# First hand-synchronised Bass version of the whole layer: causal decayed attention plus ternary/4-bit feed-forward, batch loop on all five engines

A Trainium2 kernel in raw Bass, reviewed for correctness before it was run.

## The reference

~~~python
import numpy as np
import jax
import jax.numpy as jnp
def _softmax(x, axis=-1):
    return jax.nn.softmax(x, axis=axis)
def _gelu(x):
    return jax.nn.gelu(x, approximate=True)
def _silu(x):
    return jax.nn.silu(x)
def _sigmoid(x):
    return jax.nn.sigmoid(x)
def _layernorm(x, axis=-1, eps=1e-05):
    m = jnp.mean(x, axis=axis, keepdims=True)
    v = jnp.var(x, axis=axis, keepdims=True)
    return (x - m) / jnp.sqrt(v + eps)
def _scatter_add(tgt, idx, src, axis=0):
    return tgt.at[idx].add(src)
def _segment_sum(src, seg, n):
    return jax.ops.segment_sum(src, seg, n)
kernel_name = 'mk_sandwich_d1_jaxref_r2_320b6b'
def setup_inputs(seed: int=0):
    np.random.seed(seed)
    _w = jnp.asarray
    def _L0_attn_setup():
        import jax, jax.numpy as jnp
        import numpy as np
        D_MODEL = 512
        NUM_HEADS = 16
        HEAD_DIM = D_MODEL // NUM_HEADS
        ALPHA = 1.0
        key = jax.random.key(seed)
        ks = jax.random.split(key, 9)
        B, T, D = (2, 1024, D_MODEL)
        s = 1.0 / np.sqrt(D)
        inp = {'x': jax.random.normal(ks[0], (B, T, D), dtype=jnp.float32), 'Wq': jax.random.uniform(ks[1], (D, D), jnp.float32, -s, s), 'bq': jax.random.uniform(ks[2], (D,), jnp.float32, -s, s), 'Wk': jax.random.uniform(ks[3], (D, D), jnp.float32, -s, s), 'bk': jax.random.uniform(ks[4], (D,), jnp.float32, -s, s), 'Wv': jax.random.uniform(ks[5], (D, D), jnp.float32, -s, s), 'bv': jax.random.uniform(ks[6], (D,), jnp.float32, -s, s), 'Wo': jax.random.uniform(ks[7], (D, D), jnp.float32, -s, s), 'bo': jax.random.uniform(ks[8], (D,), jnp.float32, -s, s)}
        return inp
    _L0_attn_in = _L0_attn_setup()
    def _L0_ffn_setup():
        import jax, jax.numpy as jnp
        import numpy as np
        IN_FEATURES = 512
        ACT_BITS = 4
        def _hadamard(size: int) -> np.ndarray:
            h = np.array([[1.0]], dtype=np.float64)
            while h.shape[0] < size:
                h = np.block([[h, h], [h, -h]])
            return (h / np.sqrt(size)).astype(np.float32)
        def _quantize_activations(x, bits=ACT_BITS):
            pos = 2 ** (bits - 1) - 1
            neg = 2 ** (bits - 1)
            scale = jnp.clip(jnp.max(jnp.abs(jax.lax.stop_gradient(x)), axis=-1, keepdims=True), 1e-05) / pos
            q = jnp.clip(jnp.round(x / scale), -neg, pos) * scale
            return x + jax.lax.stop_gradient(q - x)
        def _ternary_quantize_ste(w):
            scale = jnp.clip(jnp.mean(jnp.abs(jax.lax.stop_gradient(w)), axis=1, keepdims=True), 1e-05)
            n = w / scale
            tern = jnp.where(n > 0.5, 1.0, jnp.where(n < -0.5, -1.0, 0.0))
            q = tern * scale
            return w + jax.lax.stop_gradient(q - w)
        key = jax.random.key(seed)
        k1, k2 = jax.random.split(key)
        x = jax.random.normal(k1, (8, 4096, IN_FEATURES), dtype=jnp.float32)
        bound = 1.0 / np.sqrt(IN_FEATURES)
        weight = jax.random.uniform(k2, (512, IN_FEATURES), dtype=jnp.float32, minval=-bound, maxval=bound)
        return {'x': x, 'weight': weight}
    _L0_ffn_in = _L0_ffn_setup()
    _d = {'L0_attn_x': _L0_attn_in['x'], 'L0_attn_Wq': _L0_attn_in['Wq'], 'L0_attn_bq': _L0_attn_in['bq'], 'L0_attn_Wk': _L0_attn_in['Wk'], 'L0_attn_bk': _L0_attn_in['bk'], 'L0_attn_Wv': _L0_attn_in['Wv'], 'L0_attn_bv': _L0_attn_in['bv'], 'L0_attn_Wo': _L0_attn_in['Wo'], 'L0_attn_bo': _L0_attn_in['bo'], 'L0_ffn_weight': _L0_ffn_in['weight']}
    _x0 = _d['L0_attn_x']
    _d['L0_attn_x'] = jax.random.normal(jax.random.fold_in(jax.random.key(seed), 1), (8, 1024, 512), dtype=_x0.dtype)
    del _x0
    return _d
def reference(L0_attn_x, L0_attn_Wq, L0_attn_bq, L0_attn_Wk, L0_attn_bk, L0_attn_Wv, L0_attn_bv, L0_attn_Wo, L0_attn_bo, L0_ffn_weight):
    def _L0_attn_ref(x, Wq, bq, Wk, bk, Wv, bv, Wo, bo):
        import jax, jax.numpy as jnp
        import numpy as np
        D_MODEL = 512
        NUM_HEADS = 16
        HEAD_DIM = D_MODEL // NUM_HEADS
        ALPHA = 1.0
        B, T, D = x.shape
        H, hd = (NUM_HEADS, HEAD_DIM)
        def split_heads(y):
            return y.reshape(B, T, H, hd).transpose(0, 2, 1, 3)
        Q = split_heads(x @ Wq.T + bq)
        K = split_heads(x @ Wk.T + bk)
        V = split_heads(x @ Wv.T + bv)
        scores = jnp.einsum('bhid,bhjd->bhij', Q, K) / jnp.sqrt(jnp.float32(hd))
        t = jnp.arange(T)
        delta = t[:, None] - t[None, :]
        causal_mask = delta < 0
        decay = jnp.where(causal_mask, 0.0, -delta.astype(jnp.float32) ** ALPHA)
        scores = jnp.where(causal_mask, -jnp.inf, scores) + decay
        attn = jax.nn.softmax(scores, axis=-1)
        out = jnp.einsum('bhij,bhjd->bhid', attn, V)
        out = out.transpose(0, 2, 1, 3).reshape(B, T, D)
        return out @ Wo.T + bo
    def _L0_ffn_ref(x, weight):
        import jax, jax.numpy as jnp
        import numpy as np
        IN_FEATURES = 512
        ACT_BITS = 4
        def _hadamard(size: int) -> np.ndarray:
            h = np.array([[1.0]], dtype=np.float64)
            while h.shape[0] < size:
                h = np.block([[h, h], [h, -h]])
            return (h / np.sqrt(size)).astype(np.float32)
        def _quantize_activations(x, bits=ACT_BITS):
            pos = 2 ** (bits - 1) - 1
            neg = 2 ** (bits - 1)
            scale = jnp.clip(jnp.max(jnp.abs(jax.lax.stop_gradient(x)), axis=-1, keepdims=True), 1e-05) / pos
            q = jnp.clip(jnp.round(x / scale), -neg, pos) * scale
            return x + jax.lax.stop_gradient(q - x)
        def _ternary_quantize_ste(w):
            scale = jnp.clip(jnp.mean(jnp.abs(jax.lax.stop_gradient(w)), axis=1, keepdims=True), 1e-05)
            n = w / scale
            tern = jnp.where(n > 0.5, 1.0, jnp.where(n < -0.5, -1.0, 0.0))
            q = tern * scale
            return w + jax.lax.stop_gradient(q - w)
        H = jnp.asarray(_hadamard(IN_FEATURES))
        xh = x @ H
        xq = _quantize_activations(xh)
        wq = _ternary_quantize_ste(weight)
        return jnp.einsum('bsi,oi->bso', xq, wq)
    x = L0_attn_x
    x = x + _layernorm(_L0_attn_ref(_layernorm(x, axis=-1), L0_attn_Wq, L0_attn_bq, L0_attn_Wk, L0_attn_bk, L0_attn_Wv, L0_attn_bv, L0_attn_Wo, L0_attn_bo), axis=-1)
    x = x + _layernorm(_L0_ffn_ref(_layernorm(x, axis=-1), L0_ffn_weight), axis=-1)
    return x
_drawn_inputs = setup_inputs
def setup_inputs(seed=0):
    import zlib
    import numpy as np
    out = dict(_drawn_inputs(seed))
    spreads = {}
    factors = {}
    for name, (base, spread) in spreads.items():
        noise = np.random.default_rng([zlib.crc32(name.encode()), seed]).standard_normal(out[name].shape)
        drawn = base * np.exp(spread * noise) if base else spread * noise
        out[name] = jnp.asarray(drawn.astype(out[name].dtype))
    for name, factor in factors.items():
        out[name] = (out[name] * factor).astype(out[name].dtype)
    return out
~~~

## The kernel

A first version; none has passed the check yet.

The kernel runs layernorm, 16-head attention with causal linear decay, the residual, then a Hadamard, 4-bit activation and ternary-weight feed-forward with its own layernorm and residual, one batch per trip of a hardware loop. Scores are computed once by rows to find each row's maximum, then again transposed, with decay and maximum added by a three-row matmul and the mask by an identity matmul, so that the exponentials feed the value product without transposes. Projections, transposes and feed-forward products share four PSUM banks as a ring of 72 numbered jobs per batch, each evacuated by ScalarE or VectorE. All ordering is by counting semaphores that are never cleared, with waits offset by the batch index.

~~~python
from contextlib import ExitStack
import concourse.bass as bass
from concourse import mybir
P = 128
B, T, D = 8, 1024, 512
NH, HD = 16, 32
TT = T // P
KC = D // P
HALF = T // 2
EPS = 1e-5
QMAX = 7.0
ROUND = 1.5 * 2.0 ** 23
SCALE = float(HD) ** -0.5
HAD = float(D) ** -0.5
LOW = -3.0e38
ALU = mybir.AluOpType
ACT = mybir.ActivationFunctionType
F32 = mybir.dt.float32
BF16 = mybir.dt.bfloat16
AX_X = mybir.AxisListType.X
def halves(lo, hi):
    return [(a, b) for a, b in ((lo, min(hi, HALF)), (max(lo, HALF), hi)) if a < b]
def general_path(nc, x, wqT, wkT, wvT, woT, bq, bk, bv, bo, wff, hadamard, identity, decay, maskT, rank3, out):
    with ExitStack() as ctx:
        def sb(name, shape, dt):
            return ctx.enter_context(nc.sbuf_tensor("g_" + name, shape, dt))
        def sem(name):
            return ctx.enter_context(nc.semaphore("g_" + name))
        bank = ctx.enter_context(nc.psum_tensor("g_bank", [P, 2 * T], F32))
        headout = ctx.enter_context(nc.psum_tensor("g_headout", [P, T], F32))
        sums = ctx.enter_context(nc.psum_tensor("g_sums", [P, T], F32))
        w_sb = {n: sb("w" + n, [P, KC, D], F32) for n in "qkvo"}
        had = sb("had", [P, KC, D], F32)
        ident = sb("ident", [P, P], F32)
        identb = sb("identb", [P, P], BF16)
        ones = sb("ones", [P, P], F32)
        decay_sb = sb("decay", [P, T], F32)
        maskT_sb = sb("maskT", [P, P], F32)
        key_rows = sb("key_rows", [P, T], F32)
        query_rows = sb("query_rows", [P, T], F32)
        bqk = sb("bqk", [P, 2, KC], F32)
        bqs = sb("bqs", [P, KC], F32)
        bv_bc = sb("bv_bc", [P, D], F32)
        bo_bc = sb("bo_bc", [P, D], F32)
        ffscale_bc = sb("ffscale_bc", [P, D], F32)
        tern = sb("tern", [P, KC, D], BF16)
        ternT = sb("ternT", [P, KC, D], BF16)
        ffcol = sb("ffcol", [P, 4, KC], F32)
        X = sb("X", [P, TT, D], F32)
        Y = sb("Y", [P, TT, D], F32)
        xT = sb("xT", [P, KC, T], F32)
        QT = sb("QT", [P, KC, T], F32)
        KT = sb("KT", [P, KC, T], F32)
        V = sb("V", [P, TT, D], F32)
        OT = sb("OT", [P, KC, T], F32)
        PT = sb("PT", [P, 2, T], F32)
        recip = sb("recip", [P, T], F32)
        norm = sb("norm", [P, 2, D], F32)
        q16 = V[:, 0:TT // 2, :].bitcast(BF16).rearrange("p a n -> p (a n)").rearrange("p (t n) -> p t n", n=D)
        qT = OT[:, 0:KC // 2, :].bitcast(BF16).rearrange("p a n -> p (a n)").rearrange("p (c n) -> p c n", n=T)
        bnst = sb("bnst", [P, TT, 6], F32)
        mv = sb("mv", [P, TT, 2], F32)
        veps = sb("veps", [P, TT], F32)
        rstd = sb("rstd", [P, TT], F32)
        minus_half = sb("minus_half", [P, TT], F32)
        rowmax = sb("rowmax", [P, 2, TT], F32)
        amax = sb("amax", [P, TT], F32)
        qscale = sb("qscale", [P, TT], F32)
        qinv = sb("qinv", [P, TT], F32)
        qscale2 = sb("qscale2", [P, TT], F32)
        consts_in = sem("consts_in")
        ffw_in = sem("ffw_in")
        pool_consts = sem("pool_consts")
        identb_made = sem("identb_made")
        ff_sums = sem("ff_sums")
        ff_step = sem("ff_step")
        tern_turned = sem("tern_turned")
        tern_kept = sem("tern_kept")
        ffscale_spread = sem("ffscale_spread")
        ffscale_kept = sem("ffscale_kept")
        bqs_made = sem("bqs_made")
        x_in = sem("x_in")
        out_done = sem("out_done")
        final = sem("final")
        stats = sem("stats")
        veps_done = sem("veps_done")
        rstd_done = sem("rstd_done")
        normed = sem("normed")
        filled = sem("filled")
        act_kept = sem("act_kept")
        dve_kept = sem("dve_kept")
        scored = sem("scored")
        max_found = sem("max_found")
        max_turned = sem("max_turned")
        max_row = sem("max_row")
        keyed = sem("keyed")
        expd = sem("expd")
        pv_done = sem("pv_done")
        recip_done = sem("recip_done")
        head_done = sem("head_done")
        dve_step = sem("dve_step")
        dve_waited = sem("dve_waited")
        jobs = ([("turn1", "act")] * TT + [("qk", "act")] * (2 * KC * 2) + [("v", "dve")] * TT
                + [("y", "dve")] * TT + [("turn2", "act")] * TT + [("h", "dve")] * TT
                + [("turnq", "act")] * TT + [("f", "dve")] * TT)
        JOBS = len(jobs)
        KEPT = {e: sum(1 for _, k in jobs if k == e) for e in ("act", "dve")}
        kept_sem = {"act": act_kept, "dve": dve_kept}
        first = {}
        for n, (name, _) in enumerate(jobs):
            first.setdefault(name, n)
        def kept_by(n):
            e = jobs[n][1]
            return e, sum(1 for _, k in jobs[:n + 1] if k == e)
        def slot(n):
            return bank[:, (n % 4) * D:(n % 4 + 1) * D]
        block = ctx.enter_context(nc.Block())
        @block.sync
        def _(sp):
            n = 0
            for name, src in (("q", wqT), ("k", wkT), ("v", wvT), ("o", woT)):
                sp.dma_start(w_sb[name][:], src.rearrange("(c p) n -> p c n", p=P)).then_inc(consts_in, 16)
            sp.dma_start(had[:], hadamard.rearrange("(c p) n -> p c n", p=P)).then_inc(consts_in, 16)
            sp.dma_start(ident[:], identity).then_inc(consts_in, 16)
            sp.dma_start(decay_sb[:], decay).then_inc(consts_in, 16)
            sp.dma_start(maskT_sb[:], maskT).then_inc(consts_in, 16)
            sp.dma_start(key_rows[:], rank3[0]).then_inc(consts_in, 16)
            sp.dma_start(query_rows[:], rank3[1]).then_inc(consts_in, 16)
            with nc.allow_non_contiguous_dma(reason="two bias columns of 2 KiB"):
                sp.dma_start(bqk[:, 0, :], bq.rearrange("(c p) -> p c", p=P)).then_inc(consts_in, 16)
                sp.dma_start(bqk[:, 1, :], bk.rearrange("(c p) -> p c", p=P)).then_inc(consts_in, 16)
            sp.dma_start(bv_bc[:], bv.partition_broadcast(P)).then_inc(consts_in, 16)
            sp.dma_start(bo_bc[:], bo.partition_broadcast(P)).then_inc(consts_in, 16)
            sp.dma_start(Y[:, 0:KC, :], wff.rearrange("(c p) n -> p c n", p=P)).then_inc(ffw_in, 16)
            with sp.Fori(0, B) as b:
                sp.wait_ge(final, b * TT)
                sp.dma_start(X[:], x[bass.ds(b, 1)].rearrange("a (t p) n -> p (a t) n", p=P)).then_inc(x_in, 16)
                for t in range(TT):
                    sp.wait_ge(final, b * TT + (t + 1))
                    sp.dma_start(out[bass.ds(b, 1), t * P:(t + 1) * P, :].rearrange("a p n -> p (a n)"),
                                 Y[:, t, :]).then_inc(out_done, 16)
            sp.wait_ge(out_done, 16 * TT * B)
        CONSTS = 16 * 14
        @block.gpsimd
        def _(pool):
            nc.gpsimd.memset(ones[:], 1.0).then_inc(pool_consts, 1)
            nc.gpsimd.memset(minus_half[:], -0.5).then_inc(pool_consts, 1)
            pool.wait_ge(pool_consts, 2)
            with pool.Fori(0, B) as b:
                for n in range(1, 5):
                    pool.wait_ge(veps_done, b * 4 + n)
                    nc.gpsimd.tensor_tensor(rstd[:], veps[:], minus_half[:], ALU.pow).then_inc(rstd_done, 1)
        @block.scalar
        def _(act):
            act.wait_ge(consts_in, CONSTS)
            act.wait_ge(ffw_in, 16)
            nc.scalar.activation(bqs[:], bqk[:, 0, :], ACT.Copy, scale=SCALE).then_inc(bqs_made, 1)
            nc.scalar.activation(identb[:], ident[:], ACT.Copy).then_inc(identb_made, 1)
            for c in range(KC):
                if c >= 2:
                    act.wait_ge(ff_sums, c - 1)
                nc.scalar.activation(PT[:, c % 2, 0:D], Y[:, c, :], ACT.Abs,
                                     accum_out=ffcol[:, 0, c:c + 1]).then_inc(ff_sums, 1)
            for c in range(KC):
                act.wait_ge(tern_turned, c + 1)
                nc.scalar.activation(ternT[:, c, :], bank[:, c * D:c * D + D // 2].bitcast(BF16),
                                     ACT.Copy).then_inc(tern_kept, 1)
            act.wait_ge(ffscale_spread, 1)
            nc.scalar.activation(ffscale_bc[:], headout[:, 0:D], ACT.Copy).then_inc(ffscale_kept, 1)
            act.wait_ge(bqs_made, 1)
            with act.Fori(0, B) as b:
                def keep(n, dst, src, func=ACT.Copy, **kw):
                    act.wait_ge(filled, b * JOBS + (n + 1))
                    nc.scalar.activation(dst, src, func, **kw).then_inc(act_kept, 1)
                for t in range(TT):
                    n = first["turn1"] + t
                    keep(n, xT[:, :, t * P:(t + 1) * P], slot(n).rearrange("p (c n) -> p c n", c=KC))
                for m in range(2):
                    for c in range(KC):
                        for half in range(2):
                            n = first["qk"] + (m * KC + c) * 2 + half
                            keep(n, (QT, KT)[m][:, c, half * HALF:(half + 1) * HALF], slot(n), ACT.Identity,
                                 bias=(bqs[:, c:c + 1] if m == 0 else bqk[:, 1, c:c + 1]),
                                 scale=(SCALE if m == 0 else 1.0))
                for h in range(NH):
                    act.wait_ge(max_turned, b * NH + (h + 1))
                    r = h % 4
                    nc.scalar.activation(query_rows[r * HD:r * HD + 1, :], sums[0:1, :], ACT.Copy,
                                         scale=-1.0).then_inc(max_row, 1)
                    for J in range(TT):
                        n = h * TT + J
                        act.wait_ge(keyed, b * NH * TT + (n + 1))
                        if h or J >= 2:
                            act.wait_ge(pv_done, b * NH * TT + (n - 1))
                        else:
                            act.wait_ge(pv_done, b * NH * TT)
                        nc.scalar.activation(PT[:, J % 2, J * P:T], bank[:, (J % 2) * T + J * P:(J % 2 + 1) * T],
                                             ACT.Exp).then_inc(expd, 1)
                for t in range(TT):
                    n = first["turn2"] + t
                    keep(n, xT[:, :, t * P:(t + 1) * P], slot(n).rearrange("p (c n) -> p c n", c=KC))
                for t in range(TT):
                    n = first["turnq"] + t
                    keep(n, qT[:, :, t * P:(t + 1) * P],
                         slot(n)[:, 0:D // 2].bitcast(BF16).rearrange("p (c n) -> p c n", c=KC))
        @block.vector
        def _(dve):
            nstep = [0]
            def link(ins):
                nstep[0] += 1
                ins.then_inc(ff_step, 1)
                dve.wait_ge(ff_step, nstep[0])
            dve.wait_ge(consts_in, CONSTS)
            dve.wait_ge(ffw_in, 16)
            dve.wait_ge(ff_sums, KC)
            link(nc.vector.tensor_scalar(ffcol[:, 1, :], ffcol[:, 0, :], 1.0 / D, 1e-5, ALU.mult, ALU.max))
            link(nc.vector.tensor_scalar(ffcol[:, 2, :], ffcol[:, 1, :], 0.5, None, ALU.mult))
            link(nc.vector.tensor_scalar(ffcol[:, 3, :], ffcol[:, 1, :], -0.5, None, ALU.mult))
            for c in range(KC):
                link(nc.vector.tensor_scalar(V[:, c, :], Y[:, c, :], ffcol[:, 3, c:c + 1], None, ALU.is_lt))
                link(nc.vector.scalar_tensor_tensor(tern[:, c, :], Y[:, c, :], ffcol[:, 2, c:c + 1], V[:, c, :],
                                                    ALU.is_gt, ALU.subtract))
            for c in range(KC):
                link(nc.vector.tensor_scalar(V[:, KC, c * P:(c + 1) * P], ident[:], ffcol[:, 1, c:c + 1],
                                             None, ALU.mult))
            with dve.Fori(0, B) as b:
                STEPS = 4 * (2 * TT) + 2 * TT + 6 * TT + 3 + TT
                step = [0]
                def note(ins):
                    step[0] += 1
                    ins.then_inc(dve_step, 1)
                def settled():
                    dve.wait_ge(dve_step, b * STEPS + step[0])
                def take_wait():
                    dve.sem_inc(dve_waited, 1)
                def statistics(src):
                    for t in range(TT):
                        note(nc.vector.bn_stats(bnst[:, t, :], src[:, t, :]))
                    settled()
                    take_wait()
                    for t in range(TT):
                        note(nc.vector.bn_aggr(mv[:, t, :], bnst[:, t, :]))
                    settled()
                def rstd_of(n):
                    nc.vector.tensor_scalar(veps[:], mv[:, :, 1], EPS, None, ALU.add).then_inc(veps_done, 1)
                    dve.wait_ge(rstd_done, b * 4 + n)
                def turn_in(stage, base):
                    for t in range(TT):
                        if t >= 2:
                            dve.wait_ge(filled, b * JOBS + (first[stage] + t - 1))
                        nc.vector.tensor_scalar(norm[:, t % 2, :], X[:, t, :], mv[:, t, 0:1], rstd[:, t:t + 1],
                                                ALU.subtract, ALU.mult).then_inc(normed, 1)
                dve.wait_ge(x_in, b * 16 + 16)
                statistics(X)
                rstd_of(1)
                turn_in("turn1", 0)
                for t in range(TT):
                    n = first["v"] + t
                    dve.wait_ge(filled, b * JOBS + (n + 1))
                    nc.vector.tensor_tensor(V[:, t, :], slot(n), bv_bc[:], ALU.add).then_inc(dve_kept, 1)
                for h in range(NH):
                    g, r = divmod(h, 4)
                    rows = slice(r * HD, (r + 1) * HD)
                    for I in range(TT):
                        n = h * TT + I
                        W = (I + 1) * P
                        s = bank[:, (I % 2) * T:(I % 2) * T + W]
                        dve.wait_ge(scored, b * NH * TT + (n + 1))
                        if h >= 2:
                            dve.wait_ge(max_turned, b * NH + (h - 1))
                        dst = Y[:, 2 * (I % 4):2 * (I % 4) + 2, :].rearrange("p a n -> p (a n)")[:, 0:W]
                        if h == 0 and I < 4:
                            dve.wait_ge(out_done, b * 16 * TT)
                        else:
                            dve.wait_ge(max_found, b * NH * TT + (max(n - 3, 0)))
                        take_wait()
                        nc.vector.tensor_tensor_reduce(out=dst, in0=s, in1=decay_sb[:, T - W:T], scale=1.0,
                                                       scalar=LOW, op0=ALU.add, op1=ALU.max,
                                                       accum_out=rowmax[:, h % 2, I:I + 1]).then_inc(max_found, 1)
                    dve.wait_ge(pv_done, b * NH * TT + (h + 1) * TT)
                    nc.vector.reciprocal(recip[rows, :], sums[rows, :]).then_inc(recip_done, 1)
                    dve.wait_ge(recip_done, b * NH + (h + 1))
                    nc.vector.tensor_tensor(OT[rows, g, :], headout[rows, :], recip[rows, :],
                                            ALU.mult).then_inc(head_done, 1)
                dve.wait_ge(max_found, b * NH * TT + NH * TT)
                for t in range(TT):
                    n = first["y"] + t
                    dve.wait_ge(filled, b * JOBS + (n + 1))
                    nc.vector.tensor_tensor(Y[:, t, :], slot(n), bo_bc[:], ALU.add).then_inc(dve_kept, 1)
                dve.wait_ge(dve_kept, b * KEPT["dve"] + kept_by(first["y"] + TT - 1)[1])
                statistics(Y)
                rstd_of(2)
                for t in range(TT):
                    note(nc.vector.tensor_scalar(Y[:, t, :], Y[:, t, :], mv[:, t, 0:1], rstd[:, t:t + 1],
                                                 ALU.subtract, ALU.mult))
                settled()
                for t in range(TT):
                    note(nc.vector.tensor_tensor(X[:, t, :], X[:, t, :], Y[:, t, :], ALU.add))
                settled()
                statistics(X)
                rstd_of(3)
                turn_in("turn2", 0)
                for t in range(TT):
                    n = first["h"] + t
                    dve.wait_ge(filled, b * JOBS + (n + 1))
                    col = slice(t, t + 1)
                    note(nc.vector.tensor_reduce(amax[:, col], slot(n), AX_X, ALU.max,
                                                 apply_absolute_value=True))
                    settled()
                    note(nc.vector.tensor_scalar(amax[:, col], amax[:, col], HAD, 1e-5, ALU.mult, ALU.max))
                    settled()
                    note(nc.vector.tensor_scalar(qscale[:, col], amax[:, col], 1.0 / QMAX, None, ALU.mult))
                    settled()
                    note(nc.vector.reciprocal(qinv[:, col], qscale[:, col]))
                    settled()
                    note(nc.vector.tensor_scalar(qinv[:, col], qinv[:, col], HAD, None, ALU.mult))
                    settled()
                    note(nc.vector.tensor_scalar(norm[:, t % 2, :], slot(n), qinv[:, col], ROUND,
                                                 ALU.mult, ALU.add))
                    settled()
                    nc.vector.tensor_scalar(q16[:, t, :], norm[:, t % 2, :], ROUND, QMAX,
                                            ALU.subtract, ALU.min).then_inc(dve_kept, 1)
                note(nc.vector.tensor_tensor(qscale2[:], qscale[:], qscale[:], ALU.mult))
                dve.wait_ge(dve_kept, b * KEPT["dve"] + kept_by(first["h"] + TT - 1)[1])
                for t in range(TT):
                    n = first["f"] + t
                    dve.wait_ge(filled, b * JOBS + (n + 1))
                    nc.vector.tensor_tensor(Y[:, t, :], slot(n), ffscale_bc[:], ALU.mult).then_inc(dve_kept, 1)
                dve.wait_ge(dve_kept, b * KEPT["dve"] + KEPT["dve"])
                statistics(Y)
                note(nc.vector.tensor_tensor(mv[:, :, 1], mv[:, :, 1], qscale2[:], ALU.mult))
                settled()
                rstd_of(4)
                note(nc.vector.tensor_tensor(qinv[:], rstd[:], qscale[:], ALU.mult))
                settled()
                for t in range(TT):
                    note(nc.vector.tensor_scalar(Y[:, t, :], Y[:, t, :], mv[:, t, 0:1], qinv[:, t:t + 1],
                                                 ALU.subtract, ALU.mult))
                settled()
                for t in range(TT):
                    nc.vector.tensor_tensor(Y[:, t, :], Y[:, t, :], X[:, t, :], ALU.add).then_inc(final, 1)
                dve.wait_ge(final, b * TT + TT)
                assert step[0] == STEPS, (step[0], STEPS)
        @block.tensor
        def _(pe):
            pe.wait_ge(pool_consts, 1)
            pe.wait_ge(consts_in, CONSTS)
            pe.wait_ge(identb_made, 1)
            for k in range(KC):
                for c in range(KC):
                    pe.wait_ge(ff_step, 3 + 2 * (c + 1))
                    mm = pe.transpose(bank[:, k * D:k * D + D // 2].bitcast(BF16)[:, c * P:(c + 1) * P],
                                      tern[:, c, k * P:(k + 1) * P], identb[:])
                mm.then_inc(tern_turned, 1)
            pe.wait_ge(ff_step, 3 + 3 * KC)
            for c in range(KC):
                mm = pe.matmul(headout[:, c * P:(c + 1) * P], ones[:], V[:, KC, c * P:(c + 1) * P],
                               start=True, stop=True)
            mm.then_inc(ffscale_spread, 1)
            pe.wait_ge(tern_kept, KC)
            pe.wait_ge(ffscale_kept, 1)
            with pe.Fori(0, B) as b:
                def claim(n):
                    if n >= 4:
                        e, k = kept_by(n - 4)
                        pe.wait_ge(kept_sem[e], b * KEPT[e] + k)
                    else:
                        e = jobs[JOBS - 4 + n][1]
                        pe.wait_ge(kept_sem[e], b * KEPT[e])
                def product(n, lhs, rhs):
                    claim(n)
                    for k in range(KC):
                        mm = pe.matmul(slot(n), lhs(k), rhs(k), start=(k == 0), stop=(k == KC - 1))
                    mm.then_inc(filled, 1)
                def turn(stage, done, per, src, depth, idn, view):
                    for t in range(TT):
                        n = first[stage] + t
                        claim(n)
                        pe.wait_ge(done, b * per[0] + per[1] + (t + 1))
                        for k in range(KC):
                            mm = pe.transpose(view(slot(n))[:, k * P:(k + 1) * P],
                                              src[:, t % depth, k * P:(k + 1) * P], idn[:])
                        mm.then_inc(filled, 1)
                whole = lambda s: s
                turn("turn1", normed, (2 * TT, 0), norm, 2, ident, whole)
                pe.wait_ge(act_kept, b * KEPT["act"] + TT)
                for m in range(2):
                    for c in range(KC):
                        for half in range(2):
                            product(first["qk"] + (m * KC + c) * 2 + half,
                                    lambda k: w_sb["qk"[m]][:, k, c * P:(c + 1) * P],
                                    lambda k: xT[:, k, half * HALF:(half + 1) * HALF])
                for t in range(TT):
                    product(first["v"] + t, lambda k: xT[:, k, t * P:(t + 1) * P],
                            lambda k: w_sb["v"][:, k, :])
                pe.wait_ge(act_kept, b * KEPT["act"] + kept_by(first["v"] - 1)[1])
                pe.wait_ge(dve_kept, b * KEPT["dve"] + kept_by(first["v"] + TT - 1)[1])
                for h in range(NH):
                    g, r = divmod(h, 4)
                    rows = slice(r * HD, (r + 1) * HD)
                    for I in range(TT):
                        n = h * TT + I
                        if I >= 2:
                            pe.wait_ge(max_found, b * NH * TT + (n - 1))
                        elif h:
                            pe.wait_ge(expd, b * NH * TT + (h * TT - 1 + I))
                        for lo, hi in halves(0, (I + 1) * P):
                            mm = pe.matmul(bank[:, (I % 2) * T + lo:(I % 2) * T + hi],
                                           QT[rows, g, I * P:(I + 1) * P], KT[rows, g, lo:hi],
                                           start=True, stop=True)
                        mm.then_inc(scored, 1)
                    pe.wait_ge(max_found, b * NH * TT + (h + 1) * TT)
                    if h:
                        pe.wait_ge(head_done, b * NH + h)
                    for I in range(TT):
                        mm = pe.transpose(sums[0:1, I * P:(I + 1) * P], rowmax[:, h % 2, I:I + 1], ident[:])
                    mm.then_inc(max_turned, 1)
                    pe.wait_ge(max_row, b * NH + (h + 1))
                    def weigh(J):
                        n = h * TT + J
                        pe.wait_ge(expd, b * NH * TT + (n + 1))
                        for lo, hi in halves(J * P, T):
                            pe.matmul(headout[rows, lo:hi], V[:, J, h * HD:(h + 1) * HD], PT[:, J % 2, lo:hi],
                                      start=(J == 0), stop=(J == TT - 1), skip_group_check=True)
                            mm = pe.matmul(sums[rows, lo:hi], ones[:, 0:HD], PT[:, J % 2, lo:hi],
                                           start=(J == 0), stop=(J == TT - 1), skip_group_check=True)
                        mm.then_inc(pv_done, 1)
                    for J in range(TT):
                        n = h * TT + J
                        if J >= 2:
                            pe.wait_ge(expd, b * NH * TT + (n - 1))
                        for lo, hi in halves(J * P, T):
                            dst = bank[:, (J % 2) * T + lo:(J % 2) * T + hi]
                            pe.matmul(dst, KT[rows, g, J * P:(J + 1) * P], QT[rows, g, lo:hi],
                                      start=True, stop=False)
                            mm = pe.matmul(dst, key_rows[r * HD:r * HD + 3, J * P:(J + 1) * P],
                                           query_rows[r * HD:r * HD + 3, lo:hi],
                                           start=False, stop=lo != J * P)
                            if lo == J * P:
                                mm = pe.matmul(dst[:, 0:P], ident[:], maskT_sb[:], start=False, stop=True)
                        mm.then_inc(keyed, 1)
                        if J >= 1:
                            weigh(J - 1)
                    weigh(TT - 1)
                pe.wait_ge(head_done, b * NH + NH)
                pe.wait_ge(expd, b * NH * TT + NH * TT)
                for t in range(TT):
                    product(first["y"] + t, lambda k: OT[:, k, t * P:(t + 1) * P],
                            lambda k: w_sb["o"][:, k, :])
                turn("turn2", normed, (2 * TT, TT), norm, 2, ident, whole)
                pe.wait_ge(act_kept, b * KEPT["act"] + kept_by(first["turn2"] + TT - 1)[1])
                for t in range(TT):
                    product(first["h"] + t, lambda k: xT[:, k, t * P:(t + 1) * P],
                            lambda k: had[:, k, :])
                before = kept_by(first["h"] - 1 - TT)[1]
                turn("turnq", dve_kept, (KEPT["dve"], before), q16, TT, identb,
                     lambda s: s[:, 0:D // 2].bitcast(BF16))
                pe.wait_ge(act_kept, b * KEPT["act"] + KEPT["act"])
                for t in range(TT):
                    product(first["f"] + t, lambda k: qT[:, k, t * P:(t + 1) * P],
                            lambda k: ternT[:, k, :])
def kernel(L0_attn_x, L0_attn_Wq, L0_attn_bq, L0_attn_Wk, L0_attn_bk, L0_attn_Wv, L0_attn_bv, L0_attn_Wo,
           L0_attn_bo, L0_ffn_weight):
    import numpy as np
    import concourse.bacc as bacc
    from concourse.bass_utils import run_bass_kernel_spmd as run
    def turned(w):
        return np.ascontiguousarray(np.asarray(w).T)
    sylvester = np.ones((1, 1), np.float32)
    while sylvester.shape[0] < D:
        sylvester = np.block([[sylvester, sylvester], [sylvester, -sylvester]])
    il, col = np.arange(P)[:, None], np.arange(T)[None, :] - (T - P)
    decay = np.where(col <= il, col - il, LOW).astype(np.float32)
    maskT = np.where(il <= np.arange(P)[None, :], 0.0, LOW).astype(np.float32)
    j = np.arange(T, dtype=np.float32)
    rank3 = np.zeros((2, 4, HD, T), np.float32)
    rank3[0, :, 0:3] = np.stack([np.ones_like(j), j, np.ones_like(j)])
    rank3[1, :, 1:3] = np.stack([np.ones_like(j), -j])
    rank3 = rank3.reshape(2, P, T)
    arrays = {
        "x": np.ascontiguousarray(L0_attn_x),
        "wqT": turned(L0_attn_Wq), "wkT": turned(L0_attn_Wk), "wvT": turned(L0_attn_Wv),
        "woT": turned(L0_attn_Wo),
        "bq": np.asarray(L0_attn_bq), "bk": np.asarray(L0_attn_bk), "bv": np.asarray(L0_attn_bv),
        "bo": np.asarray(L0_attn_bo),
        "wff": np.ascontiguousarray(L0_ffn_weight),
        "hadamard": sylvester, "identity": np.eye(P, dtype=np.float32), "decay": decay, "maskT": maskT, "rank3": rank3,
    }
    nc = bacc.Bacc("TRN2", target_bir_lowering=False, num_devices=1)
    args = [nc.dram_tensor(n, a.shape, mybir.dt.from_np(a.dtype), kind="ExternalInput").ap()
            for n, a in arrays.items()]
    out = nc.dram_tensor("out", (B, T, D), F32, kind="ExternalOutput").ap()
    general_path(nc, *args, out)
    r = run(nc, [arrays], core_ids=[0])
    return r.results[0]["out"]
~~~

## The check

The check is the build for the chip, then a run in the instruction-level simulator with its race detector on. The run must end, and the outputs must be finite and agree with the reference within bounds. The ways it can end:

A. it passes
B. a data race: two accesses to the same memory (SBUF, PSUM or DRAM) that nothing orders, a PSUM bank conflict among them
C. a semaphore race: a wait that different increments can meet, or an increment or clear that is not ordered with a wait and can change what the wait sees
D. deadlock or hang: instructions wait on each other for ever, whether the build finds the cycle, the simulator stops, or the run times out
E. NaN or inf turns up in an output or on the way
F. wrong values: finite, but they differ from the reference by more than the check allows
G. a read of memory that was never written or still holds another tile's data, or an access out of bounds
H. the build refuses the kernel: no space, an operand or instruction that the hardware rules do not allow, or a check of the builder such as low-precision accumulation
I. the chip stops the program with an error

## The review, before the run

**Job ring.** `slot(n)` is one 2 KiB bank, and `claim(n)` waits for job n-4 to be kept. There are 72 jobs: 40 kept by ScalarE and 32 by VectorE. The code increments `filled` 8+16+6·8 = 72 times, `act_kept` 40 and `dve_kept` 32. For n<4, `claim` waits for all 32 VectorE keeps of the previous batch. `before` for turnq is `kept_by(39)` = 16, which is right.

**Attention banks.**
- Scores alternate between two 2-bank halves. For I>=2 PE waits `max_found` n-1, so tile n-2 has been read. For I<2 of a later head it waits `expd` h*8-1+I, the last exp in that half.
- In the transposed pass, J>=2 waits `expd` n-1, and J<2 is covered by the wait for all `max_found`.
- PE and its reader are never in the same bank. PE also waits for all `expd` and `head_done` before the y jobs.

**`headout` and `sums`.** PE waits `head_done` before it transposes the maxima into `sums[0:1]`, and `max_row` before `weigh` overwrites them. J=0 starts both banks of the head's own quadrant over all columns, so later partial-width accumulations find their bits set.

**SBUF reuse.**
- `PT`: the `pv_done` n-1 wait frees the buffer from n-2.
- `rowmax`: `max_turned` h-1 covers head h-2.
- `Y` scratch: four slots, `max_found` n-3 covers n-4. The first four uses wait `out_done` b·128, and eight stores of 16 make exactly 128.
- `q16` over `V`, `qT` over `OT`: the earlier PE reads precede a later `filled`.
- `norm` waits two `filled` back. `X` reloads after all eight `final`.
- `rstd`: Pool writes only after `veps_done`, which follows the old readers.

**VectorE self-ordering.** Notes per batch: 64 (statistics) + 16 + 48 + 3 + 8 = 139, which equals `STEPS`. `reciprocal` into `recip` is followed by a `recip_done` wait, and each in-place chain counted by `note` by `settled()`.

**Preamble.** 14 constant loads give 224 = `CONSTS`. `link` reaches 3+8+4 = 15, matching `3 + 3 * KC`. `ternT` and `ffscale_bc` reach their readers through PE's waits on `tern_kept` and `ffscale_kept`.

**Deadlock.** Following each engine through one batch and into the next, every wait is on an increment issued earlier in the dependency order.

**Space.** SBUF comes to about 201,100 bytes per partition against about 212,990 usable (the Trainium skill's SBUF page). PSUM is 4+2+2 banks, exactly full.

**Layouts and values.**
- `decay_sb[:, T-W:T]` gives j-i with the mask at j>i. `maskT` keeps jl<=il.
- The three-row product is -max + j - i.
- Heads land at partition r·32 of chunk g, as `woT` expects.
- LOW stays finite through the add and the identity product, and exp gives 0.
- Every element of `sums[0:1, :]` and of the exp input is written first.
- Folding `qscale` into the last layernorm through `qscale2` keeps epsilon right. The 1.5·2^23 trick rounds half to even, and a -8 clamp is not needed.

**Numerics.** Adding -max to j near 1000 rounds at about 3e-5, so some activations near a half step can flip by one quantum. With a feed-forward spread near 45 quanta, a flip moves an output by roughly 0.02 in a small share of tokens. Any fp32 ordering causes some flips, so sane bounds should tolerate this.

**Least trusted.** The accumulation-group bookkeeping comes first. `weigh` never stops the first bank of `headout` and `sums`, and relies on `skip_group_check=True`. The later `pe.transpose(sums[0:1, ...])` has no such flag. The masked group also closes on `dst[:, 0:P]` only. By the PSUM rules this is harmless, since `last_mm` has no effect and start acts per bank and quadrant; only a stricter check would object. After that come operand forms: Pool `pow`, K=3 matmuls at partition 96, and `"a p n -> p (a n)"` with a size-1 dynamic dimension. Nothing shown forbids them.

Chances: A 60, B 7, C 3, D 4, E 3, F 8, G 3, H 11, I 1.

Forecast: A.

## The result

The version passed the check.

## Why

The run shows only that this version passes. No variant with a part left out is shown, so the reasons below come from reading the code, and every slip named is not run.

**Job ring.** Four PSUM banks serve 72 jobs per batch. `claim(n)` waits until job n-4 has been kept, counted on the semaphore of the engine that keeps it. The batch offsets 40 and 32 are computed from the `jobs` list, which also gives each stage its first job number. The loops that fill and keep are written separately and have to agree with that list; here they do. Waiting for job n-5 instead would let PE write a bank that is still being read.

**Score halves.** In the row pass, PE waits `max_found` to n-1 for I>=2, so tiles up to n-2 have been read. For the first two tiles of a later head it waits `b * NH * TT + (h * TT - 1 + I)` on `expd`. For I=0 that covers the previous head's J=6 and for I=1 its J=7, the last users of those halves. This wait is a second guard: earlier in PE's own program, `weigh(TT - 1)` of the previous head has already waited on `expd` for all eight of that head's exponentials.

**`sums` used twice.** The same tensor holds the transposed maxima in row 0 and later the softmax sums. PE waits `head_done` before the transposes and `max_row` before the value products. The first wait keeps the transposes behind VectorE's reads for the previous head. The wait on all of head h's `max_found` gives the order for `sums` as well, since VectorE computes those maxima after its `recip_done` wait for head h-1.

**Accumulation with shrinking width.** In `weigh`, `start=(J == 0)` covers all 1024 columns, one bank at a time, in the head's own 32-partition quadrant. Later, narrower products then add. The Trainium skill's PSUM page says `first_mm` clears bits over a whole bank in the written quadrants and that `last_mm` has no observable effect. The missing stop on the first bank is therefore harmless by that rule. A start on the mask matmul would have replaced the scores in those 128 columns with the mask.

**Finite mask.** `LOW` is -3.0e38. With -inf, the identity product would form 0 times infinity, which is NaN.

**Output semaphore.** VectorE reuses `Y` only at `out_done` of b·128, the full total of all earlier stores. Stores of batch b come later, after `final`, so their increments cannot fill that count.

**VectorE chains.** `settled()` stands between the dependent steps counted by `note`, other chains wait on semaphores such as `recip_done`, `rstd_done`, `dve_kept` or `final`, and `assert step[0] == STEPS` holds the 139 increments per batch to the offset. Without the assert, a wrong `STEPS` would shift every `dve_step` wait of later batches.

**One place without a wait of its own.** In the h stage, `norm[:, t % 2, :]` is rewritten two tiles after the `q16` instruction read it. That read increments `dve_kept`, while `settled()` waits on `dve_step`. The order rests on the `settled()` waits in between: the `dve_step` increments they wait for come from VectorE instructions issued after that read, and the race detector accepted it.

**Not settled.** No error figure is shown, so the numerical margin and the number of activations that round to a different quantum are unknown. The purpose of `take_wait()` is not shown either.

## On a chip

No chip run is shown. By the code's waits, PE and its readers stay out of each other's bank and quadrant, but a collision-free run on silicon is not run.

## The review in hindsight

The forecast was right. What decided it was counting real totals against the waits: 72 fills, 40 and 32 keeps, 139 notes, 224 for the constants and 128 per batch for the stores. The SBUF sum was also worked out, and the accumulation flags were checked against the bank-and-quadrant rule instead of being taken as a fault because they look irregular.

One gap is real. "`norm` waits two `filled` back" is true of `turn_in`, but the h stage rewrites the same two buffers under no such wait. There, from t=4 on, `filled` guarantees that the tile four back was kept, not the tile two back. The case closes through the `settled()` waits on VectorE instructions issued after that read, and the review did not say so.

Two steps were thinner than the rest. The deadlock paragraph states a conclusion without a trace. The numerics paragraph assumes that "sane bounds should tolerate this"; the pass shows that whatever flips occurred stayed within the bounds, without showing how many there were or how much margin was left.

## What to carry to other kernels

When semaphores are never cleared and a loop repeats, compute each per-trip total from the code and check that every offset uses exactly that number. For DMA semaphores, wait for the full total and check that no later transfer's increments can fill that count before the earlier ones have landed. For PSUM groups of changing width, check that every bank and quadrant that later matmuls add to gets a start from its own first matmul, and that no other start falls in the same bank and quadrant before the group's last product there. For each reused buffer, visit every stage that uses it, since a wait in one stage may not cover another. Before calling a wait the one that prevents a race, check whether an earlier wait on the same engine already gives that order.
